# A change to a kernel

A Trainium2 kernel in Tile. Each change is traced through the code before it is run; then its result is given, and at the end why.

## The inputs

From the reference program:

~~~python
kernel_name = 'mk_xattn_ffn_d2_seqx_r4_e822e7'
~~~

The reference program's inputs, by name, type and shape:

~~~text
x: float32 [16, 512, 256]
ctx_1024: float32 [16, 64, 256]
mask_SxS2_bk0: bool [512, 64]
mask_BxS2_bk1: bool [16, 64]
L0_xattn_Wq: float32 [256, 256]
L0_xattn_bq: float32 [256]
L0_xattn_Wk: float32 [256, 256]
L0_xattn_bk: float32 [256]
L0_xattn_Wv: float32 [256, 256]
L0_xattn_bv: float32 [256]
L0_xattn_Wo: float32 [256, 256]
L0_xattn_bo: float32 [256]
L0_ffn_Wr: float32 [256, 8]
L0_ffn_br: float32 [8]
L0_ffn_W_up: float32 [4, 256, 682]
L0_ffn_b_up: float32 [4, 682]
L0_ffn_W_down: float32 [8, 682, 256]
L0_ffn_b_down: float32 [8, 256]
L1_xattn_wq: float32 [256, 256]
L1_xattn_bq: float32 [256]
L1_xattn_wk: float32 [256, 256]
L1_xattn_bk: float32 [256]
L1_xattn_wv: float32 [256, 256]
L1_xattn_bv: float32 [256]
L1_xattn_wo: float32 [256, 256]
L1_xattn_bo: float32 [256]
L1_ffn_Wg: float32 [8, 256, 256]
L1_ffn_Wu: float32 [8, 256, 256]
L1_ffn_Wd: float32 [8, 256, 256]
L1_ffn_Wr: float32 [256, 8]
L1_ffn_temperature: float32 [1]
~~~

## The kernel

This version passes the check below. Parts that the changes do not touch are left out, as marked.

~~~python
import math
from contextlib import ExitStack
import numpy as np
import concourse.bass as bass
import concourse.tile as tile
from concourse import mybir
from concourse.masks import make_identity
from concourse._compat import with_exitstack
F32 = mybir.dt.float32
F32R = mybir.dt.float32r
F16 = mybir.dt.float16
BF16 = mybir.dt.bfloat16
# ... lines 13 to 17 left out
PSUM = bass.MemoryType.PSUM
DRAM = bass.MemoryType.DRAM
P = 128
B, S, D = 16, 512, 256
SK = 64
H, HD = 16, 16
NP = H // 2
VW = 2 * HD + 2
NT = B * S
NJ = S // P
NC = D // P
NE = 8
CAP = NT // NE
# ... lines 31 to 34 left out
FLAST = FCH[-1][1]
ROW = D + NE
I1 = 256
EPS = 1e-5
NEG = -100000000.0
BIG = 1e30
# ... lines 41 to 46 stand in the diff
def bc(ap, axis, shape):
    return ap.unsqueeze(axis).to_broadcast(shape)
@with_exitstack
def xattn_moe_kernel(ctx: ExitStack, tc: tile.TileContext, a: dict, out: bass.AP):
    nc = tc.nc
    const = ctx.enter_context(tc.tile_pool(name="const", bufs=1))
    dram = ctx.enter_context(tc.tile_pool(name="dram", bufs=1, space=DRAM))
    x1_d = dram.tile([NT, D], F32, name="x1_d")
    h1_d = dram.tile([NT, ROW], F32, name="h1_d")
    w1_d = dram.tile([NE, P, 3 * 2 * NC * I1], F32, name="w1_d")
    k_d = [dram.tile([2, B, D, 2 * SK], F32, name=f"k_d{n}") for n in range(2)]
    q_d = [dram.tile([B, 2, D, S], F32, name=f"q_d{n}") for n in range(2)]
    nm_d = [dram.tile([B, 32, S], F32, name=f"nm_d{n}") for n in range(2)]
    ident = const.tile([P, P], F32, name="ident")
    make_identity(nc, ident)
    esh = const.tile([P, 1], F32, name="esh")
    nc.gpsimd.memset(esh, ESH)
    neg = const.tile([P, 1], F32, name="neg")
    nc.gpsimd.memset(neg, NEG)
    ones2 = const.tile([32, 2, SK], F32, name="ones2")
    nc.gpsimd.memset(ones2, 1.0)
    nc.gpsimd.affine_select(
        out=ones2, in_=ones2, pattern=[[-2, 2], [0, SK]], compare_op=ALU.is_ge,
        fill=0.0, base=0, channel_multiplier=1,
    )
    nc.gpsimd.affine_select(
        out=ones2, in_=ones2, pattern=[[2, 2], [0, SK]], compare_op=ALU.is_ge,
# ... lines 74 to 80 left out
    nc.vector.tensor_scalar(odd[:, 0:1], odd[:, 0:1], -1.0, 1.0, ALU.mult, ALU.add)
    users = {}
    def take(t, b):
        assert users.get(id(t)) is None, "still in use"
        users[id(t)] = b
    def leave(t):
        users[id(t)] = None
    def keyed(n, pool, nk, nv):
        lay[n]["kst"], lay[n]["vbd"] = [], []
        for i in range(nk):
            k = pool.tile([P, NP, 2 * SK], F32R, name=f"kst{i}")
            nc.vector.memset(k.bitcast(F32), 0.0)
            nc.vector.tensor_copy(
                k[KR:P], bc(ones2.rearrange("r i k -> r (i k)"), 1, [32, NP, 2 * SK])
            )
            lay[n]["kst"].append(k)
        for i in range(nv):
            v = pool.tile([P, NP, 3, VW], BF16, name=f"vbd{i}")
            nc.vector.memset(v, 0.0)
            nc.vector.memset(v[0:64, :, 0, HD : HD + 1], 1.0)
            nc.vector.memset(v[64:128, :, 0, VW - 1 : VW], 1.0)
            lay[n]["vbd"].append(v)
    lay = {}
    def layer(n, pool):
        w = {}
        for k in "qo":
            for s in "hl":
                w[k + s] = pool.tile([P, NC, D], F32R, name=f"w{k}{s}{n}")
        w["v3"] = pool.tile([P, B // 2, 3, D], BF16, name=f"v3{n}")
        w["bq"] = pool.tile([P, NC], F32, name=f"bq{n}")
        w["bo"] = pool.tile([P, D], F32, name=f"bo{n}")
        lay[n] = w
    def products(ps, pairs):
        last = len(pairs) - 1
        for i, ((lh, ll), (rh, rl)) in enumerate(pairs):
# ... lines 116 to 121 stand in the diff
        ve = wk.tile([P, NJ], F32, tag="ln_ve", name="ln_ve")
        rs = wk.tile([P, NJ], F32, tag="ln_rs", name="ln_rs")
        t = wk.tile([P, NJ], F32, tag="ln_t", name="ln_t")
        for j in range(NJ):
            nc.vector.bn_stats(st[:, j, :], x[:, j, :])
        for j in range(NJ):
            nc.vector.bn_aggr(mv[:, j, :], st[:, j, :])
        v = nc.vector
        v.tensor_scalar(ve, mv[:, :, 1], EPS, None, ALU.add)
        v.tensor_scalar(
            rs.bitcast(I32), ve.bitcast(I32), -0.5, float(0x5F3759DF), ALU.mult, ALU.add
        )
        for _ in range(3):
            v.scalar_tensor_tensor(t, rs, -0.5, rs, ALU.mult, ALU.mult)
            v.tensor_tensor(t, t, ve, ALU.mult)
            v.scalar_tensor_tensor(rs, t, 1.5, rs, ALU.add, ALU.mult)
        if act:
            v.scalar_tensor_tensor(t, mv[:, :, 0], -1.0, rs, ALU.mult, ALU.mult)
# ... lines 140 to 142 left out
                )
        else:
            for j in range(NJ):
                nc.vector.tensor_scalar(
                    h[:, j, :], x[:, j, :], mv[:, j, 0:1], rs[:, j : j + 1], ALU.subtract, ALU.mult
                )
# ... lines 149 to 170 stand in the diff
                for c in range(NC)
            ])
# ... lines 173 to 209 stand in the diff
                    nc.tensor.matmul(
                        sc[:, bass.ts(k, P)], lhsT=T[:KR, p, bass.ts(j, P)], rhs=kst[:KR, p, :],
                        start=True, stop=True,
                    )
# ... lines 214 to 229 stand in the diff
                ps[:32, bass.ts(j, P)], nm[:, j].rearrange("p i s q -> p (i s q)").bitcast(F32), ident
            )
        nmT = wk.tile([32, S], F32, tag="nmT", name="nmT")
        nc.scalar.copy(nmT, ps[:32, :])
        nc.sync.dma_start(out=nm_d[n][b], in_=nmT)
# ... lines 235 to 245 stand in the diff
            if n == 1:
                nc.vector.scalar_tensor_tensor(e, ps, 0.0, penT, ALU.min, ALU.add)
                nc.scalar.activation(e, e, AF.Exp, bias=esh)
            else:
# ... lines 250 to 312 stand in the diff
                    ((oT[0][:, 2 * k + c, :], oT[1][:, 2 * k + c, :]), (w["oh"][:, c, :], w["ol"][:, c, :]))
                    for c in range(NC)
# ... lines 315 to 323 stand in the diff
        nc.sync.dma_start(out=w["bq"], in_=a[f"bq{n}"])
        nc.vector.tensor_scalar(w["bq"], w["bq"], 0.25, None, ALU.mult)
        bk = sp.tile([P, NC], F32, name=f"bk{n}")
        nc.sync.dma_start(out=bk, in_=a[f"bk{n}"])
        bv = sp.tile([P, D], F32, name=f"bv{n}")
        nc.sync.dma_start(out=bv, in_=a[f"bv{n}"].partition_broadcast(P))
        cx = sp.tile([P, NC, B * SK], F32, tag="big", name="cx")
        nc.sync.dma_start(out=cx, in_=a["ctxT"].rearrange("(c p) k -> p c k", p=P))
        cT = [sp.tile([P, NC, B * SK], F32R, tag=f"cT{s}", name=f"cT{s}") for s in "hl"]
        def load(k, hi, lo, scale=1.0):
            t = sp.tile([P, NC, D], F32, tag="wst", name="wst", bufs=2)
            nc.sync.dma_start(out=t, in_=a[f"W{k}{n}"].rearrange("(c p) m -> p c m", p=P))
            nc.scalar.activation(hi, t, AF.Copy, scale=scale)
            nc.vector.scalar_tensor_tensor(lo, t, scale, hi, ALU.mult, ALU.subtract)
        wk_ = [sp.tile([P, NC, D], F32R, tag=f"wk{s}", name=f"wk{s}") for s in "hl"]
        wv_ = [sp.tile([P, NC, D], F32R, tag=f"wv{s}", name=f"wv{s}") for s in "hl"]
        load("k", *wk_)
        for c in range(NC):
            nc.scalar.copy(cT[0][:, c, :], cx[:, c, :])
            nc.vector.tensor_tensor(cT[1][:, c, :], cx[:, c, :], cT[0][:, c, :], ALU.subtract)
        load("q", w["qh"], w["ql"], 0.25)
        yield
        for m in range(NC):
            for half in range(2):
                cols = bass.ts(half, 512)
                ps = bank("k")
                products(ps, [
                    ((wk_[0][:, c, bass.ts(m, P)], wk_[1][:, c, bass.ts(m, P)]), (cT[0][:, c, cols], cT[1][:, c, cols]))
# ... lines 352 to 354 left out
                kf = sp.tile([P, 512], F32, tag="kf", name="kf", bufs=2)
                nc.scalar.activation(kf, ps, AF.Identity, bias=b1)
                kk = [sp.tile([P, 8, 2, SK], F32R, tag=f"kk{s}", name=f"kk{s}", bufs=2) for s in "hl"]
                for i in range(2):
                    o1 = odd[:, i : i + 1]
                    kv = kf.rearrange("p (b k) -> p b k", k=SK)
                    nc.scalar.activation(kk[0][:, :, i], kv, AF.Copy, scale=o1)
                    nc.vector.scalar_tensor_tensor(kk[1][:, :, i], kv, o1, kk[0][:, :, i], ALU.mult, ALU.subtract)
                for s in range(2):
                    nc.sync.dma_start(
                        out=k_d[n][s, bass.ts(half, 8), bass.ts(m, P)].rearrange("b p k -> p b k"),
                        in_=kk[s].rearrange("p b i k -> p b (i k)").bitcast(F32),
                    )
                yield
        load("v", *wv_)
        load("o", w["oh"], w["ol"])
        yield
        for t in range(B // 2):
            ps = bank("v")
            products(ps[:, :D], [
                ((cT[0][:, c, bass.ts(t, P)], cT[1][:, c, bass.ts(t, P)]), (wv_[0][:, c, :], wv_[1][:, c, :]))
                for c in range(NC)
            ])
            v = sp.tile([P, D], F32, tag="vv", name="vv", bufs=2)
            nc.vector.tensor_tensor(v, ps[:, :D], bv, ALU.add)
            nc.vector.tensor_copy(w["v3"][:, t, 0, :], v)
            nc.gpsimd.tensor_tensor(v, v, w["v3"][:, t, 0, :], ALU.subtract)
            nc.vector.tensor_copy(w["v3"][:, t, 1, :], v)
            nc.gpsimd.tensor_tensor(w["v3"][:, t, 2, :], v, w["v3"][:, t, 1, :], ALU.subtract)
            yield
    def copy_dve(o, i):
        nc.vector.tensor_copy(o, i)
    def copy_act(o, i):
        nc.scalar.copy(o, i)
    hp = ctx.enter_context(tc.tile_pool(name="hp", bufs=1))
    gates = hp.tile([P, NJ, NE, B], F32, name="gates")
    with tc.tile_pool(name="wa1", bufs=1) as w1, tc.tile_pool(name="pa", bufs=8, space=PSUM) as pa:
        stack = ctx.enter_context(ExitStack())
        def bank(name):
            return pa.tile([P, 512], F32, tag="bank", name=name)
        layer(0, w1)
        keyed(0, w1, 3, 2)
        with tc.tile_pool(name="setup0", bufs=1) as sp:
            for _ in prepare(0, sp, bank):
                pass
        wk = stack.enter_context(tc.tile_pool(name="wa", bufs=2))
        wr0 = w1.tile([P, NC, NE], F32, name="wr0")
        nc.sync.dma_start(out=wr0, in_=a["Wr0"].rearrange("(c p) e -> p c e", p=P))
# ... lines 403 to 426 stand in the diff
                    nc.tensor.matmul(
                        ps[:, bass.ts(j, NE)], lhsT=hT[:, c, bass.ts(j, P)], rhs=wr0[:, c, :],
                        start=(c == 0), stop=(c == NC - 1),
                    )
            z = wk.tile(sh, F32, tag="z", name="z")
            nc.vector.tensor_tensor(
                z, ps[:, : NJ * NE].rearrange("p (j e) -> p j e", e=NE), bc(br0, 1, sh), ALU.add
            )
            zs = wk.tile([P, NJ], F32, tag="zs", name="zs")
# ... lines 436 to 460 stand in the diff
            tc.tile_pool(name="pb", bufs=8, space=PSUM) as pb:
        def bank(name):
            return pb.tile([P, 512], F32, tag="bank", name=name)
        stackb = ctx.enter_context(ExitStack())
        grp = w1.tile([P, 8, 16], F32, name="grp")
# ... lines 466 to 474 left out
        bup = w1.tile([P, NE // 2, NF], F32, name="bup")
        nc.sync.dma_start(out=bup, in_=a["b_up"])
        def split_w(hi, lo, t):
            nc.scalar.copy(hi, t)
            nc.gpsimd.tensor_tensor(lo, t, hi, ALU.subtract)
        def load_up(g):
            w = [wp.tile([P, NC, F0], F32R, tag=f"wup{s}", name=f"wup{s}") for s in "hl"]
            for c in range(NC):
                t = wp.tile([P, F0], F32, tag="wst", name="wst")
                nc.sync.dma_start(out=t, in_=a["W_up"][g, bass.ts(c, P), :])
                split_w(w[0][:, c, :], w[1][:, c, :], t)
            return w
        def load_down(e):
            w = [wp.tile([P, NF, D], F32R, tag=f"wdn{s}", name=f"wdn{s}") for s in "hl"]
            full = (NF - 1) * FC
            t = wp.tile([P, NF, D], F32, tag="wst2", name="wst2", bufs=1)
# ... lines 491 to 501 left out
        posf = w1.tile([P, NJ, NE, B], F32, name="posf")
        with tc.tile_pool(name="tk", bufs=1) as tk, tc.tile_pool(name="setup1", bufs=1) as sp:
# ... lines 504 to 510 left out
            ps = bank("ps_g")
            for j in range(NJ):
                nc.tensor.transpose(ps[:, bass.ts(j, P)], gates[:, j].rearrange("p e b -> p (e b)"), ident)
            nc.vector.tensor_copy(v.rearrange("r p j -> r j p"), ps.rearrange("r (j p) -> r j p", j=NJ))
            v = v.rearrange("r p j -> r (p j)")
            def over_rows(m, x, name):
                t = bank(name)
                nc.tensor.matmul(t[:, 0:1], lhsT=m, rhs=x, start=True, stop=True)
                return t[:, 0:1]
            kv = prepare(1, sp, bank)
            thr = tk.tile([P, 1], I32, name="thr")
            nc.vector.memset(thr, 0)
            with tc.tile_pool(name="tk2", bufs=2) as t2:
                for bit in range(29, -1, -1):
                    cand = t2.tile([P, 1], I32, tag="cand", name="cand")
                    nc.vector.tensor_scalar(cand, thr, 1 << bit, None, ALU.bitwise_or)
                    ge = t2.tile([P, S], F32, tag="ge", name="ge")
                    cnt = t2.tile([P, 1], F32, tag="cnt", name="cnt")
                    nc.vector.tensor_scalar(
                        ge, v, cand.bitcast(F32), None, ALU.is_ge, ALU.add, accum_out=cnt
# ... lines 531 to 535 left out
                    if bit % 2 == 0:
                        next(kv, None)
            for _ in kv:
                pass
            thf = thr.bitcast(F32)
            gt = tk.tile([P, S], F32, name="gt")
            ngt = tk.tile([P, 1], F32, name="ngt")
            nc.vector.tensor_scalar(gt, v, thf, None, ALU.is_gt, ALU.add, accum_out=ngt)
            eq = tk.tile([P, S], F32, name="eq")
            nc.vector.tensor_scalar(eq, v, thf, None, ALU.is_equal)
            zero = tk.tile([P, S], F32, name="zero")
            nc.gpsimd.memset(zero, 0.0)
            run = tk.tile([P, S], F32, name="run")
            nc.vector.tensor_tensor_scan(run, eq, zero, 0.0, ALU.add, ALU.add)
            room = tk.tile([P, 1], F32, name="room")
            nc.vector.tensor_scalar(room, over_rows(same, ngt, "ps_gt"), -1.0, float(CAP), ALU.mult, ALU.add)
            nc.vector.tensor_tensor(room, room, over_rows(low, run[:, S - 1 : S], "ps_eq"), ALU.subtract)
            sel = tk.tile([P, S], F32, name="sel")
            nc.vector.scalar_tensor_tensor(sel, run, room, eq, ALU.is_le, ALU.mult)
            nc.vector.tensor_tensor(sel, sel, gt, ALU.add)
            run2 = tk.tile([P, S], F32, name="run2")
            nc.vector.tensor_tensor_scan(run2, sel, zero, 0.0, ALU.add, ALU.add)
            off = tk.tile([P, 1], F32, name="off")
            nc.vector.tensor_copy(off, over_rows(low, run2[:, S - 1 : S], "ps_off"))
            slot = tk.tile([P, P, NJ], F32, name="slot")
            nc.vector.scalar_tensor_tensor(
                slot.rearrange("r p j -> r (p j)"), run2, off, sel, ALU.add, ALU.mult
            )
            ps = bank("ps_s")
            for j in range(NJ):
                nc.tensor.transpose(ps[:, bass.ts(j, P)], slot[:, :, j], ident)
            nc.vector.tensor_copy(posf.rearrange("p j e b -> p (j e b)"), ps)
        flat = "p j e b -> p (j e b)"
        posi = w1.tile([P, NJ, NE, B], I32, name="posi")
        lo = w1.tile([P, NJ, NE, B], F16, name="lo")
        hi = w1.tile([P, NJ, NE, B], F16, name="hi")
        part = w1.tile([P, NJ * NE * B], I32, name="part")
# ... lines 573 to 577 left out
        iota = w1.tile([P, P], F16, name="iota")
# ... lines 579 to 586 left out
        blk = w1.tile([P, B], F32, name="blk")
        nc.gpsimd.iota(blk, [[4, B]], base=0, channel_multiplier=0, allow_small_or_imprecise_dtypes=True)
# ... lines 589 to 595 left out
        wk = stackb.enter_context(tc.tile_pool(name="wb", bufs=2))
        wm = stackb.enter_context(tc.tile_pool(name="wbm", bufs=1))
        def select(e):
# ... lines 599 to 626 left out
            idx = wk.tile([P, NS], I32, tag="idx", name="idx", bufs=3)
            nc.vector.scalar_tensor_tensor(idx, pid[:, :NS], 128.0, part, ALU.mult, ALU.add)
            toks = []
            for t in range(NS):
                tok = wk.tile([P, ROW], F32, tag="tok", name="tok", bufs=12)
                nc.gpsimd.indirect_dma_start(
                    out=tok, out_offset=None, in_=h1_d[:, :],
                    in_offset=bass.IndirectOffsetOnAxis(ap=idx[:, t : t + 1], axis=0),
                )
                toks.append(tok)
            return idx, toks
        mids = []
        for i in range(2):
# ... lines 640 to 643 left out
            mids.append((mh, ml))
        def split_expert(e):
            for i, k in enumerate(("Wg", "Wu", "Wd")):
# ... lines 647 to 653 left out
                nc.vector.scalar_tensor_tensor(w[:, 1], t, s, w[:, 0], ALU.mult, ALU.subtract)
# ... lines 655 to 658 left out
                yield
        def background():
            for e in range(NE):
                yield from split_expert(e)
        bg = background()
        chosen = {0: select(0)}
        for e in range(NE):
            if e + 1 < NE:
# ... lines 667 to 671 left out
            idx, toks = chosen.pop(e)
            wup, wdn = wups[g], wdns.pop(e)
            for half in range(CAP // 512):
                tT = [wk.tile([P, NC, 512], F32R, tag=f"tT{s}", name=f"tT{s}") for s in "hl"]
                for c in range(NC):
                    ps = bank("ps_tT")
                    for i in range(4):
                        nc.tensor.transpose(ps[:, bass.ts(i, P)], toks[4 * half + i][:, bass.ts(c, P)], ident)
                    split_ps(tT[0][:, c, :], tT[1][:, c, :], ps)
                mh, ml = mids[half]
                for f, (f0, fs) in enumerate(FCH):
                    ps = bank("ps_up")
# ... lines 684 to 687 left out
                    m = wk.tile([P, 512], F32, tag="m", name="m", bufs=3)
                    nc.scalar.activation(m[:fs], ps[:fs, :], AF.Silu, bias=bup[:fs, g, f : f + 1])
                    nc.scalar.copy(mh[:fs, f, :], m[:fs])
                    nc.vector.tensor_tensor(ml[:fs, f, :], m[:fs], mh[:fs, f, :], ALU.subtract)
                next(bg, None)
                for i in range(4):
                    t = 4 * half + i
                    ps = bank("ps_dn")
                    ks = [fs + 1 if f == NF - 1 else fs for f, (f0, fs) in enumerate(FCH)]
                    products(ps[:, :D], [
                        ((mh[:k, f, bass.ts(i, P)], ml[:k, f, bass.ts(i, P)]), (wdn[0][:k, f, :], wdn[1][:k, f, :]))
                        for f, k in enumerate(ks)
                    ])
                    y = wk.tile([P, D], F32, tag="y", name="y", bufs=4)
                    nc.vector.tensor_scalar(y, ps[:, :D], toks[t][:, D + e : D + e + 1], None, ALU.mult)
                    nc.gpsimd.indirect_dma_start(
                        out=x1_d[:, :],
                        out_offset=bass.IndirectOffsetOnAxis(ap=idx[:, t : t + 1], axis=0),
                        in_=y, in_offset=None, compute_op=ALU.add,
                    )
                next(bg, None)
        for _ in bg:
            pass
        stackb.close()
    with tc.tile_pool(name="wc", bufs=1) as wk, tc.tile_pool(name="wc1", bufs=1) as w1, \
            tc.tile_pool(name="pc", bufs=3, space=PSUM) as pc:
        def bank(name):
            return pc.tile([P, 512], F32, tag="bank", name=name)
        keyed(1, w1, 1, 1)
        wr16 = w1.tile([P, NC, 2 * NE], F32R, name="wr16")
        wrt = w1.tile([P, NC, NE], F32, name="wrt")
        nc.sync.dma_start(out=wrt, in_=a["Wr1"].rearrange("(c p) e -> p c e", p=P))
        nc.vector.tensor_copy(wr16[:, :, 0:NE], wrt)
        nc.vector.tensor_tensor(wr16[:, :, NE:], wrt, wr16[:, :, 0:NE], ALU.subtract)
        rtemp = w1.tile([P, 1], F32, name="rtemp")
        nc.sync.dma_start(out=rtemp, in_=a["temperature"].partition_broadcast(P))
        nc.vector.reciprocal(rtemp, rtemp)
        nc.vector.tensor_scalar(rtemp, rtemp, -1.0, None, ALU.mult)
        hq8 = w1.tile([P, NJ, SK], U8, name="hq8")
        nc.sync.dma_start(out=hq8, in_=a["mask_q"].rearrange("(p j) k -> p j k", j=NJ))
        hq = w1.tile([P, NJ, SK], F32, name="hq")
        nc.vector.tensor_scalar(hq, hq8, -1.0, 1.0, ALU.mult, ALU.add)
        hb8 = w1.tile([P, B, SK], U8, name="hb8")
# ... lines 731 to 734 left out
        hb = w1.tile([P, B, SK], BF16, name="hb")
        nc.vector.tensor_scalar(hb, hb8, -1.0, 1.0, ALU.mult, ALU.add)
        def hidden(wk, b):
            hi = wk.tile([P, NJ, SK], I32, tag="hid", name="hid")
            hf = wk.tile([P, NJ, SK], F32, tag="hidf", name="hidf")
            sh = [P, NJ, SK]
            nc.vector.tensor_tensor(hf, hq, bc(hb[:, b, :], 1, sh), ALU.max)
# ... lines 742 to 744 left out
            nc.vector.tensor_scalar(al, al, BIG, -BIG, ALU.mult, ALU.add)
            pen = wk.tile([P, NJ, 2, SK], F32, tag="pen", name="pen")
            for i in range(2):
                nc.gpsimd.tensor_tensor(pen[:, :, i, :], hf, bc(al, 2, sh), ALU.mult)
            return hi, pen
        before = w1.tile([P, NE, NE], F32, name="before")
        nc.gpsimd.memset(before, 1.0)
        nc.gpsimd.affine_select(
            out=before, in_=before, pattern=[[1, NE], [-1, NE]], compare_op=ALU.is_gt,
            fill=0.0, base=0, channel_multiplier=0,
# ... lines 755 to 761 stand in the diff
            nc.vector.tensor_scalar(inh, z, rtemp, 80.0, ALU.mult, ALU.min)
            nc.scalar.activation(inh, inh, AF.Exp)
            nc.vector.tensor_scalar(inh, inh, 1.0, None, ALU.add)
            nc.vector.reciprocal(inh, inh)
            zone = small("r_zone")
            nc.vector.tensor_scalar(zone, inh, GOLDEN_UPPER, None, ALU.is_le)
            nc.vector.scalar_tensor_tensor(zone, inh, GOLDEN_LOWER, zone, ALU.is_ge, ALU.mult)
            dist = small("r_dist")
            nc.vector.tensor_scalar(dist, inh, GOLDEN_CENTER, None, ALU.subtract)
            nc.vector.scalar_tensor_tensor(dist, dist, -1.0, dist, ALU.mult, ALU.max)
            wt = wk.tile(sh, F32, tag="r_w", name="r_w", bufs=2)
            nc.scalar.activation(wt, dist, AF.Exp, scale=-1.0 / 0.1)
# ... lines 774 to 787 stand in the diff
            sums = small("r_sum", [P, NJ])
            def normalise(t):
                nc.vector.tensor_reduce(sums, t, AX.X, ALU.add)
                nc.vector.tensor_scalar(sums, sums, 1e-8, None, ALU.max)
# ... lines 792 to 821 stand in the diff
                nc.tensor.matmul(
                    ps[:NE, :], lhsT=wr16[:, c, :NE], rhs=hT[1][:, c, :], start=False, stop=(c == NC - 1)
# ... lines 824 to 830 stand in the diff
            zv = ps[:, : NJ * 2 * NE].rearrange("p (j s e) -> p s j e", s=2, e=NE)
# ... lines 832 to 839 stand in the diff
            nc.sync.dma_start(
                out=w.rearrange("p m s c i -> p (m s c i)").bitcast(F32), in_=w1_d[e]
# ... lines 842 to 863 stand in the diff
                        js = bass.ts(2 * jj + k, P)
                        products(ps[:, bass.ts(k, D)], [
                            ((hh[i][0][:, js], hh[i][1][:, js]), (w[:, 2, 0, i, :], w[:, 2, 1, i, :]))
                            for i in range(NC)
                        ])
                    for k in range(2):
                        j = 2 * jj + k
                        nc.vector.scalar_tensor_tensor(
# ... lines 872 to 878 stand in the diff
                    gu = []
                    for m in range(2):
                        ps = pc.tile([P, 512], F32, tag="gu", name="gu", bufs=3)
                        products(ps, [
                            ((w[:, m, 0, c, bass.ts(i, P)], w[:, m, 1, c, bass.ts(i, P)]), (hT[0][:, c, :], hT[1][:, c, :]))
                            for c in range(NC)
                        ])
                        gu.append(ps)
                    th = wk.tile([P, S], F32, tag="th", name="th", bufs=2)
                    nc.scalar.activation(th, gu[0], AF.Tanh, scale=0.5)
                    nc.vector.scalar_tensor_tensor(th, th, 1.0, gu[0], ALU.add, ALU.mult)
                    nc.vector.tensor_tensor(th, th, gu[1], ALU.mult)
                    hs = [wk.tile([P, S], F32R, tag=f"hh{s}", name=f"hh{s}", bufs=4) for s in "hl"]
# ... lines 892 to 906 stand in the diff
def kernel(**inputs):
    import concourse.bacc as bacc
    from concourse.bass_utils import run_bass_kernel_spmd
    i = {k: np.asarray(v) for k, v in inputs.items()}
    host = {
        "x": i["x"],
        "ctxT": i["ctx_1024"].reshape(B * SK, D).T,
# ... lines 914 to 916 left out
    for n in range(2):
        for k in "qkvo":
            host[f"W{k}{n}"] = i[f"L0_xattn_W{k}"] if n == 0 else i[f"L1_xattn_w{k}"].T
# ... lines 920 to 923 left out
    bup = np.zeros((NE // 2, P, NF), np.float32)
    for f, (f0, fs) in enumerate(FCH):
# ... lines 926 to 935 left out
    out = nc.dram_tensor("out_0", (B, S, D), F32, kind="ExternalOutput").ap()
# ... lines 937 to 940 left out
~~~

## The check

Each version is built for the chip and then run in the instruction-level simulator with its race detector on. The run must end, and the outputs must be finite and agree with the reference within bounds. A version can fail by a data race, a semaphore race, a deadlock, NaN or inf, wrong values, a read of memory that it has not written, or a refusal by the build. The simulator fills memory that was never written with NaN and refuses most reads of bytes that still belong to an earlier tile. Tile gives a tile its slot at its first write; tiles of one tag take their slots in the order in which the code first writes them, while other ready work may be reordered; a deadlock over slots is found when the kernel is built. The race detector takes semaphore waits and drains, with what follows from them, as order. Queue order serves between TensorE's matmuls and transposes, except in the row-tile case below; on another engine it does not order a compute instruction's write after an earlier compute instruction's read, whatever the distance. It also counts as data races, when nothing orders them, two engines on one PSUM bank and 32-partition quadrant, reads included; two matmuls from different row tiles of one tiling mode into one bank and quadrant; and two Pool instructions in which different Q7 cores both read or both write the same 16 partitions, the cores being counted from each operand's start partition. A wait on an engine's compute instruction covers its earlier compute instructions. Most reads of SBUF or PSUM bytes last written under another tensor's name are refused, padding included.

## Change 1, to the kernel above

~~~diff
--- before.py
+++ after.py
@@ -41,6 +41,17 @@
 KR = 96
 KM = 4
 ESH = 15 * math.log(2.0)
+LAG1, START1 = 80, 126
+TIMES1 = {
+    "ln": (17, 1), "hT": (25, 1), "q": (29, 2), "kst": (32, 1), "sc": (43, 1.5), "pen": (55, 1), "nm": (58, 1),
+    "vbd": (65, 1), "sT": (66, 1.5), "av": (81, 1.5), "ln2": (96, 1), "h2T": (106, 1), "zT": (111, 1), "z": (114, 1),
+    "route": (117, 2),
+}
+LAG0 = 19
+TIMES0 = {
+    "ln": (4, 1), "hT": (12, 1), "q": (16, 1), "kst": (19, 1), "sc": (27, 1), "nm": (38, 1), "vbd": (44, 1),
+    "sT": (45, 1), "av": (57, 1), "ln2": (68, 1), "h2T": (75, 1), "r": (79, 1),
+}
 GOLDEN_CENTER = 1.0 / math.e
 GOLDEN_LOWER = 0.5 - math.log(4.0 / 3.0)
 GOLDEN_UPPER = 0.5
@@ -116,6 +127,14 @@
             nc.tensor.matmul(ps, lhsT=lh, rhs=rl, start=(i == 0), stop=False)
             nc.tensor.matmul(ps, lhsT=ll, rhs=rh, start=False, stop=False)
             nc.tensor.matmul(ps, lhsT=lh, rhs=rh, start=False, stop=(i == last))
+    def clock(times):
+        now = [0]
+        def at(name, i=0):
+            t0, step = times[name]
+            while now[0] < t0 + i * step:
+                now[0] += 1
+                yield True
+        return at
     def layernorm(wk, x, h, act):
         st = wk.tile([P, NJ, 6], F32, tag="ln_st", name="ln_st")
         mv = wk.tile([P, NJ, 2], F32, tag="ln_mv", name="ln_mv")
@@ -149,22 +168,23 @@
     def split_ps(hi, lo, ps):
         nc.scalar.copy(hi, ps)
         nc.vector.tensor_tensor(lo, ps, hi, ALU.subtract)
-    def attention(n, b, wk, bank, acc, opt):
+    def attention(n, b, wk, bank, acc, opt, at):
         w = lay[n]
+        kst, vbd = w["kst"][b % len(w["kst"])], w["vbd"][b % len(w["vbd"])]
+        yield from at("ln")
         h = wk.tile([P, NJ, D], F32, tag="h", name="h", bufs=1)
         layernorm(wk, acc, h, opt["act"])
         nc.gpsimd.tensor_tensor(acc, acc, bc(w["bo"], 1, [P, NJ, D]), ALU.add)
-        for _ in range(opt["gaps"][0]):
-            yield
         hT = [wk.tile([P, NC, S], F32R, tag=f"hT{s}", name=f"hT{s}", bufs=1) for s in "hl"]
         for c in range(NC):
+            yield from at("hT", c)
             ps = bank("hT")
             for j in range(NJ):
                 nc.tensor.transpose(ps[:, bass.ts(j, P)], h[:, j, bass.ts(c, P)], ident)
             split_ps(hT[0][:, c, :], hT[1][:, c, :], ps)
-            yield
         q = [wk.tile([P, NC, S], F32R, tag=f"q{s}", name=f"q{s}", bufs=1) for s in "hl"]
         for m in range(NC):
+            yield from at("q", m)
             ps = bank("q")
             products(ps, [
                 ((w["qh"][:, c, bass.ts(m, P)], w["ql"][:, c, bass.ts(m, P)]), (hT[0][:, c, :], hT[1][:, c, :]))
@@ -173,37 +193,25 @@
             bq = w["bq"][:, m : m + 1]
             nc.scalar.activation(q[0][:, m, :], ps, AF.Identity, bias=bq)
             nc.vector.scalar_tensor_tensor(q[1][:, m, :], ps, bq, q[0][:, m, :], ALU.add, ALU.subtract)
-            if m == NC - 1:
-                for s in range(2):
-                    nc.sync.dma_start(
-                        out=q_d[n][b, s].rearrange("(m p) t -> p m t", p=P), in_=q[s].bitcast(F32)
-                    )
-            yield
+        for s in range(2):
+            nc.sync.dma_start(out=q_d[n][b, s].rearrange("(m p) t -> p m t", p=P), in_=q[s].bitcast(F32))
         T = wk.tile([P, NP, S], F32R, tag="T", name="T", bufs=opt["T"])
-        kst, vbd = w["kst"][b % len(w["kst"])], w["vbd"][b % len(w["vbd"])]
+        for i, s in enumerate((0, 1, 0)):
+            nc.sync.dma_start(
+                out=T[bass.ts(i, 32)].bitcast(F32), in_=q_d[n][b, s].rearrange("(q r) t -> r q t", r=32)
+            )
+        yield from at("kst")
         take(kst, b)
         for i, s in enumerate((0, 0, 1)):
             nc.sync.dma_start(
                 out=kst[bass.ts(i, 32)].bitcast(F32), in_=k_d[n][s, b].rearrange("(q r) k -> r q k", r=32)
             )
-        for i, s in enumerate((0, 1, 0)):
-            nc.sync.dma_start(
-                out=T[bass.ts(i, 32)].bitcast(F32), in_=q_d[n][b, s].rearrange("(q r) t -> r q t", r=32)
-            )
-        hidden, penT = None, None
-        if n == 1:
-            hidden, pen = opt["hidden"](wk, b)
-            ps = bank("pen")
-            for j in range(NJ):
-                nc.tensor.transpose(ps[:, bass.ts(j, P)], pen[:, j].rearrange("p i k -> p (i k)"), ident)
-            penT = wk.tile([P, S], F32, tag="penT", name="penT")
-            nc.scalar.copy(penT, ps)
-        for _ in range(opt["gaps"][1]):
-            yield
+        hidden = opt["hidden"](wk, b) if n == 1 else None
         mx = wk.tile([P, NJ, H], F32, tag="mx", name="mx")
         nm = wk.tile([P, NJ, 2, 2, NP], F32R, tag="nm", name="nm")
         for j in range(NJ):
             for g in range(2):
+                yield from at("sc", 2 * j + g)
                 sc = bank("sc")
                 for k in range(4):
                     p = 4 * g + k
@@ -214,16 +222,26 @@
                 scv = sc.rearrange("p (h k) -> p h k", k=SK)
                 if n == 1:
                     nc.vector.copy_predicated(
-                        scv, bc(hidden[:, j, :], 1, [P, 8, SK]), bc(neg, 2, [P, 8, SK])
+                        scv, bc(hidden[0][:, j, :], 1, [P, 8, SK]), bc(neg, 2, [P, 8, SK])
                     )
                 nc.vector.tensor_reduce(mx[:, j, bass.ts(g, 8)], scv, AX.X, ALU.max)
-                yield
         for i in range(2):
             m = mx.rearrange("p j (q i) -> p i j q", i=2)[:, i]
             nc.vector.tensor_scalar(nm[:, :, i, 0, :], m, -1.0, None, ALU.mult)
         for i in range(2):
             m = mx.rearrange("p j (q i) -> p i j q", i=2)[:, i]
             nc.vector.scalar_tensor_tensor(nm[:, :, i, 1, :], m, -1.0, nm[:, :, i, 0, :], ALU.mult, ALU.subtract)
+        penT = None
+        if n == 1:
+            yield from at("pen")
+            ps = bank("pen")
+            for j in range(NJ):
+                nc.tensor.transpose(
+                    ps[:, bass.ts(j, P)], hidden[1][:, j].rearrange("p i k -> p (i k)"), ident
+                )
+            penT = wk.tile([P, S], F32, tag="penT", name="penT")
+            nc.scalar.copy(penT, ps)
+        yield from at("nm")
         ps = bank("nm")
         for j in range(NJ):
             nc.tensor.transpose(
@@ -235,11 +253,16 @@
         nc.sync.dma_start(
             out=T[KR : KR + KM].bitcast(F32), in_=nm_d[n][b].rearrange("(r q) t -> r q t", q=NP)
         )
-        for _ in range(opt["gaps"][2]):
-            yield
-        eh = wk.tile([P, NP, S], F16, tag="eh", name="eh")
-        el = wk.tile([P, NP, S], F16, tag="el", name="el")
+        yield from at("vbd")
+        take(vbd, b)
+        rows = bass.ts(b % 2, SK)
+        vsrc = w["v3"][rows, b // 2].rearrange("k t (q i d) -> k i q t d", i=2, d=HD)
+        nc.vector.tensor_copy(vbd[0:64, :, :, 0:HD], vsrc[:, 0])
+        nc.vector.tensor_copy(vbd[64:128, :, :, HD + 1 : VW - 1], vsrc[:, 1])
+        eh = wk.tile([P, NP, S], F16, tag="eh", name="eh", bufs=opt["e"])
+        el = wk.tile([P, NP, S], F16, tag="el", name="el", bufs=opt["e"])
         for p in range(NP):
+            yield from at("sT", p)
             ps = bank("sT")
             nc.tensor.matmul(ps, lhsT=kst[: KR + KM, p, :], rhs=T[: KR + KM, p, :], start=True, stop=True)
             e = wk.tile([P, S], F32, tag="e", name="e", bufs=3)
@@ -250,63 +273,54 @@
                 nc.scalar.activation(e, ps, AF.Exp, bias=esh)
             opt["copy_e"](eh[:, p, :], e)
             nc.gpsimd.tensor_tensor(el[:, p, :], e, eh[:, p, :], ALU.subtract)
-            if p == 4:
-                take(vbd, b)
-                rows = bass.ts(b % 2, SK)
-                vsrc = w["v3"][rows, b // 2].rearrange("k t (q i d) -> k i q t d", i=2, d=HD)
-                nc.vector.tensor_copy(vbd[0:64, :, :, 0:HD], vsrc[:, 0])
-                nc.vector.tensor_copy(vbd[64:128, :, :, HD + 1 : VW - 1], vsrc[:, 1])
-            yield
         leave(kst)
-        yield
-        for jj in range(NJ // 2):
-            o = wk.tile([P, 2, D], F32, tag="o", name="o")
-            for k in range(2):
-                j = 2 * jj + k
-                js = bass.ts(j, P)
-                ov = o[:, k, :].rearrange("p (h d) -> p h d", d=HD)
-                if opt["wide"]:
-                    for g in range(2):
-                        av = bank("av")[:, : 4 * 3 * VW].rearrange("p (q w) -> p q w", q=4)
-                        for i in range(4):
-                            p = 4 * g + i
-                            vb = vbd[:, p].rearrange("k t w -> k (t w)")
-                            nc.tensor.matmul(av[:, i], lhsT=eh[:, p, js], rhs=vb, start=True, stop=False)
-                            nc.tensor.matmul(
-                                av[:, i, : 2 * VW], lhsT=el[:, p, js], rhs=vb[:, : 2 * VW], start=False, stop=True
-                            )
-                        avv = av.rearrange("p q (t i d) -> p t q i d", t=3, i=2)
-                        rc = wk.tile([P, 8], F32, tag="rc", name="rc")
-                        og = ov[:, bass.ts(g, 8), :]
-                        og4 = og.rearrange("p (q i) d -> p q i d", i=2)
-                        nc.vector.reciprocal(rc.rearrange("p (q i) -> p q i", i=2), avv[:, 0, :, :, HD])
-                        nc.vector.tensor_copy(og4, avv[:, 2, :, :, :HD])
-                        nc.vector.tensor_tensor(og4, avv[:, 1, :, :, :HD], og4, ALU.add)
-                        nc.vector.tensor_tensor(og4, avv[:, 0, :, :, :HD], og4, ALU.add)
-                        nc.vector.tensor_tensor(og, og, bc(rc, 2, [P, 8, HD]), ALU.mult)
-                        yield
-                else:
-                    av = bank("av")
-                    for p in range(NP):
-                        terms = [(eh, 2), (el, 1), (eh, 1), (el, 0), (eh, 0)]
-                        for i, (t, v) in enumerate(terms):
-                            nc.tensor.matmul(
-                                av[:, bass.ts(p, VW)], lhsT=t[:, p, js], rhs=vbd[:, p, v, :],
-                                start=(i == 0), stop=(i == len(terms) - 1),
-                            )
-                    avv = av[:, : H * (HD + 1)].rearrange("p (h d) -> p h d", d=HD + 1)
-                    rc = wk.tile([P, H], F32, tag="rc", name="rc")
-                    nc.vector.reciprocal(rc, avv[:, :, HD])
-                    nc.vector.tensor_tensor(ov, avv[:, :, 0:HD], bc(rc, 2, [P, H, HD]), ALU.mult)
-                    yield
-            yield
+        os = [wk.tile([P, 2, D], F32, tag="o", name="o", bufs=2) for _ in range(NJ // 2)]
+        def values(j):
+            js = bass.ts(j, P)
+            ov = os[j // 2][:, j % 2, :].rearrange("p (h d) -> p h d", d=HD)
+            if opt["wide"]:
+                for g in range(2):
+                    av = bank("av")[:, : 4 * 3 * VW].rearrange("p (q w) -> p q w", q=4)
+                    for i in range(4):
+                        p = 4 * g + i
+                        vb = vbd[:, p].rearrange("k t w -> k (t w)")
+                        nc.tensor.matmul(av[:, i], lhsT=eh[:, p, js], rhs=vb, start=True, stop=False)
+                        nc.tensor.matmul(
+                            av[:, i, : 2 * VW], lhsT=el[:, p, js], rhs=vb[:, : 2 * VW], start=False, stop=True
+                        )
+                    avv = av.rearrange("p q (t i d) -> p t q i d", t=3, i=2)
+                    rc = wk.tile([P, 8], F32, tag="rc", name="rc", bufs=2)
+                    og = ov[:, bass.ts(g, 8), :]
+                    og4 = og.rearrange("p (q i) d -> p q i d", i=2)
+                    nc.vector.reciprocal(rc.rearrange("p (q i) -> p q i", i=2), avv[:, 0, :, :, HD])
+                    nc.vector.tensor_copy(og4, avv[:, 2, :, :, :HD])
+                    nc.vector.tensor_tensor(og4, avv[:, 1, :, :, :HD], og4, ALU.add)
+                    nc.vector.tensor_tensor(og4, avv[:, 0, :, :, :HD], og4, ALU.add)
+                    nc.vector.tensor_tensor(og, og, bc(rc, 2, [P, 8, HD]), ALU.mult)
+            else:
+                av = bank("av")
+                for p in range(NP):
+                    terms = [(eh, 2), (el, 1), (eh, 1), (el, 0), (eh, 0)]
+                    for i, (t, v) in enumerate(terms):
+                        nc.tensor.matmul(
+                            av[:, bass.ts(p, VW)], lhsT=t[:, p, js], rhs=vbd[:, p, v, :],
+                            start=(i == 0), stop=(i == len(terms) - 1),
+                        )
+                avv = av[:, : H * (HD + 1)].rearrange("p (h d) -> p h d", d=HD + 1)
+                rc = wk.tile([P, H], F32, tag="rc", name="rc", bufs=2)
+                nc.vector.reciprocal(rc, avv[:, :, HD])
+                nc.vector.tensor_tensor(ov, avv[:, :, 0:HD], bc(rc, 2, [P, H, HD]), ALU.mult)
+        oTs = {}
+        def turned(jj):
             ps = bank("oT")
             for k in range(2):
                 for c in range(NC):
-                    nc.tensor.transpose(ps[:, bass.ts(2 * k + c, P)], o[:, k, bass.ts(c, P)], ident)
-            oT = [wk.tile([P, 2 * NC, P], F32R, tag=f"oT{s}", name=f"oT{s}") for s in "hl"]
+                    nc.tensor.transpose(ps[:, bass.ts(2 * k + c, P)], os[jj][:, k, bass.ts(c, P)], ident)
+            oT = [wk.tile([P, 2 * NC, P], F32R, tag=f"oT{s}", name=f"oT{s}", bufs=2) for s in "hl"]
             split_ps(oT[0].rearrange("p a t -> p (a t)"), oT[1].rearrange("p a t -> p (a t)"), ps)
-            yield
+            oTs[jj] = oT
+        def projected(jj):
+            oT = oTs.pop(jj)
             ps = bank("o")
             for k in range(2):
                 products(ps[:, bass.ts(k, D)], [
@@ -315,9 +329,13 @@
                 ])
             av2 = acc[:, 2 * jj : 2 * jj + 2, :].rearrange("p j d -> p (j d)")
             nc.vector.tensor_tensor(av2, ps, av2, ALU.add)
-            if jj == NJ // 2 - 1:
+        for i, (f, x) in enumerate((
+            (values, 0), (values, 1), (values, 2), (turned, 0), (values, 3), (projected, 0), (turned, 1), (projected, 1)
+        )):
+            yield from at("av", i)
+            f(x)
+            if i == 4:
                 leave(vbd)
-            yield
     def prepare(n, sp, bank):
         w = lay[n]
         nc.sync.dma_start(out=w["bo"], in_=a[f"bo{n}"].partition_broadcast(P))
@@ -403,24 +421,24 @@
         br0 = w1.tile([P, NE], F32, name="br0")
         nc.sync.dma_start(out=br0, in_=a["br0"].partition_broadcast(P))
         sh = [P, NJ, NE]
-        opt0 = {"act": True, "copy_e": copy_act, "wide": False, "T": 3, "gaps": (2, 6, 5)}
+        opt0 = {"act": True, "copy_e": copy_act, "wide": False, "T": 2, "e": 2}
         def block(b):
+            at = clock(TIMES0)
             acc = wk.tile([P, NJ, D], F32, tag="acc", name="acc", bufs=5)
             nc.sync.dma_start(out=acc, in_=a["x"][b].rearrange("(p j) d -> p j d", j=NJ))
-            yield from attention(0, b, wk, bank, acc, opt0)
+            yield from attention(0, b, wk, bank, acc, opt0, at)
+            yield from at("ln2")
             nc.sync.dma_start(out=x1_d[bass.ts(b, S), :].rearrange("(p j) d -> p j d", j=NJ), in_=acc)
             h1 = wk.tile([P, NJ, ROW], F32, tag="h1", name="h1", bufs=1)
             layernorm(wk, acc, h1[:, :, 0:D], True)
-            yield
-            yield
-            yield
             hT = wk.tile([P, NC, S], F32, tag="h1T", name="h1T", bufs=1)
             for c in range(NC):
+                yield from at("h2T", c)
                 ps = bank("h1T")
                 for j in range(NJ):
                     nc.tensor.transpose(ps[:, bass.ts(j, P)], h1[:, j, bass.ts(c, P)], ident)
                 nc.scalar.copy(hT[:, c, :], ps)
-                yield
+            yield from at("r")
             ps = bank("r")
             for j in range(NJ):
                 for c in range(NC):
@@ -436,25 +454,18 @@
             nc.vector.tensor_reduce(zs, z, AX.X, ALU.max)
             nc.gpsimd.tensor_tensor(z, z, bc(zs, 2, sh), ALU.subtract)
             nc.scalar.activation(z, z, AF.Exp)
-            yield
             zr = wk.tile([P, NJ], F32, tag="zr", name="zr")
             nc.vector.tensor_reduce(zr, z, AX.X, ALU.add)
             nc.vector.reciprocal(zr, zr)
             nc.gpsimd.tensor_tensor(h1[:, :, D:ROW], z, bc(zr, 2, sh), ALU.mult)
             nc.gpsimd.tensor_tensor(gates[:, :, :, b], z, bc(zr, 2, sh), ALU.mult)
             nc.sync.dma_start(out=h1_d[bass.ts(b, S), :].rearrange("(p j) d -> p j d", j=NJ), in_=h1)
-            yield
-        def pipeline(gens, lag):
-            active, tick = [], 0
-            gens = list(gens)
-            while gens or active:
-                if gens and tick % lag == 0:
-                    active.append(gens.pop(0))
-                for g in list(active):
-                    if next(g, "end") == "end":
-                        active.remove(g)
-                tick += 1
-        pipeline([block(b) for b in range(B)], 12)
+        active, todo, tick = [], [block(b) for b in range(B)], 0
+        while todo or active:
+            if todo and tick % LAG0 == 0:
+                active.append(todo.pop(0))
+            active = [g for g in active if next(g, None) is not None]
+            tick += 1
         stack.close()
     layer(1, ctx.enter_context(tc.tile_pool(name="lay1", bufs=1)))
     with tc.tile_pool(name="wb1", bufs=1) as w1, tc.tile_pool(name="wbw", bufs=2) as wp, \
@@ -755,7 +766,7 @@
         )
         sh = [P, NJ, NE]
         sh4 = [P, NJ, NE, NE]
-        def routing(z):
+        def routing(z, at):
             def small(name, shape=sh):
                 return wk.tile(shape, F32, tag=name, name=name)
             inh = small("r_inh")
@@ -774,14 +785,14 @@
             fb = small("r_fb")
             nc.scalar.activation(fb, dist, AF.Exp, scale=-1.0 / 0.3)
             nc.gpsimd.tensor_tensor(wt, wt, zone, ALU.mult)
-            yield
+            yield from at("route", 0)
             c1, c2 = small("r_c1", sh4), small("r_c2", sh4)
             other, own = bc(fb, 2, sh4), bc(fb, 3, sh4)
             nc.vector.tensor_tensor(c1, other, own, ALU.is_gt)
             nc.vector.tensor_tensor(c2, other, own, ALU.is_equal)
             nc.gpsimd.tensor_tensor(c2, c2, bc(before, 1, sh4), ALU.mult)
             nc.gpsimd.tensor_tensor(c1, c1, c2, ALU.add)
-            yield
+            yield from at("route", 1)
             rank = small("r_rank")
             nc.vector.tensor_reduce(rank, c1, AX.X, ALU.add)
             nc.vector.scalar_tensor_tensor(fb, rank, 1.5, fb, ALU.is_lt, ALU.mult)
@@ -792,30 +803,31 @@
                 nc.vector.reciprocal(sums, sums)
                 nc.vector.tensor_tensor(t, t, bc(sums, 2, sh), ALU.mult)
             normalise(fb)
-            yield
+            yield from at("route", 2)
             none = small("r_none", [P, NJ])
             nc.vector.tensor_reduce(none, wt, AX.X, ALU.add)
             nc.vector.tensor_scalar(none, none, 1e-8, None, ALU.is_lt)
             nc.vector.tensor_tensor(fb, fb, bc(none, 2, sh), ALU.mult)
             nc.vector.tensor_tensor(wt, wt, fb, ALU.add)
             normalise(wt)
-            yield
             return wt
-        opt1 = {"act": False, "copy_e": copy_act, "wide": True, "hidden": hidden, "T": 1, "gaps": (2, 6, 5)}
+        opt1 = {"act": False, "copy_e": copy_act, "wide": True, "hidden": hidden, "T": 1, "e": 1}
         def attended(b, res):
             acc = wk.tile([P, NJ, D], F32, tag="acc", name="acc", bufs=3)
             nc.sync.dma_start(out=acc, in_=x1_d[bass.ts(b, S), :].rearrange("(p j) d -> p j d", j=NJ))
-            yield from attention(1, b, wk, bank, acc, opt1)
-            h3 = wk.tile([P, NJ, D], F32, tag="h", name="h3")
+            at = clock(TIMES1)
+            yield from attention(1, b, wk, bank, acc, opt1, at)
+            yield from at("ln2")
+            h3 = wk.tile([P, NJ, D], F32, tag="h", name="h3", bufs=1)
             layernorm(wk, acc, h3, False)
-            yield
             hT = [wk.tile([P, NC, S], F32R, tag=f"h3T{s}", name=f"h3T{s}", bufs=2) for s in "hl"]
             for c in range(NC):
+                yield from at("h2T", c)
                 ps = bank("h3T")
                 for j in range(NJ):
                     nc.tensor.transpose(ps[:, bass.ts(j, P)], h3[:, j, bass.ts(c, P)], ident)
                 split_ps(hT[0][:, c, :], hT[1][:, c, :], ps)
-                yield
+            yield from at("zT")
             ps = bank("zT")
             for c in range(NC):
                 nc.tensor.matmul(ps[: 2 * NE, :], lhsT=wr16[:, c, :], rhs=hT[0][:, c, :], start=(c == 0), stop=False)
@@ -824,7 +836,7 @@
                 )
             zT = wk.tile([2 * NE, S], F32, tag="zT", name="zT")
             nc.scalar.copy(zT, ps[: 2 * NE, :])
-            yield
+            yield from at("z")
             ps = bank("z")
             for j in range(NJ):
                 nc.tensor.transpose(ps[:, bass.ts(j, 2 * NE)], zT[:, bass.ts(j, P)], ident[: 2 * NE, : 2 * NE])
@@ -832,8 +844,7 @@
             z = wk.tile(sh, F32, tag="z", name="z")
             nc.vector.tensor_copy(z, zv[:, 1])
             nc.vector.tensor_tensor(z, zv[:, 0], z, ALU.add)
-            yield
-            wt = yield from routing(z)
+            wt = yield from routing(z, at)
             res[b] = (acc, hT, wt)
         def weights(e):
             w = wk.tile([P, 3, 2, NC, I1], F32R, tag="wexp", name="wexp", bufs=2)
@@ -842,22 +853,27 @@
             )
             return w
         res = {}
-        for _ in attended(0, res):
-            pass
-        NSTEP = 66
+        todo, active = list(range(B)), []
+        tick = [-START1]
+        def advance(k):
+            stop = tick[0] + k
+            while tick[0] < stop:
+                while todo and tick[0] >= LAG1 * todo[0] - START1:
+                    active.append(attended(todo.pop(0), res))
+                active[:] = [g for g in active if next(g, None) is not None]
+                tick[0] += 1
+        advance(START1)
         w = weights(0)
         for b in range(B):
+            while b not in res:
+                advance(1)
             acc, hT, wt = res.pop(b)
-            nxt = attended(b + 1, res) if b + 1 < B else iter(())
-            state = [0.0]
-            def advance(k):
-                state[0] += k
-                while state[0] >= 1:
-                    state[0] -= 1
-                    next(nxt, None)
-            pend = None
-            def down(pend):
-                hh, w, e = pend
+            due = [LAG1 * b]
+            def step(k):
+                due[0] += k * LAG1 / (NE * 6)
+                if due[0] > tick[0]:
+                    advance(due[0] - tick[0])
+            def down(hh, w, e):
                 for jj in range(NJ // 2):
                     ps = pc.tile([P, 512], F32, tag="dn", name="dn", bufs=2)
                     for k in range(2):
@@ -872,7 +888,8 @@
                             acc[:, j, :], ps[:, bass.ts(k, D)], wt[:, j, e : e + 1], acc[:, j, :],
                             ALU.mult, ALU.add,
                         )
-                    advance(NSTEP / 32)
+                    step(1)
+            pend = None
             for e in range(NE):
                 hh = []
                 for i in range(NC):
@@ -892,15 +909,13 @@
                     nc.scalar.copy(hs[0], th)
                     nc.gpsimd.tensor_tensor(hs[1], th, hs[0], ALU.subtract)
                     hh.append(hs)
-                    advance(NSTEP / 32)
+                    step(2)
                 if pend is not None:
-                    down(pend)
+                    down(*pend)
                 pend = (hh, w, e)
                 if e + 1 < NE or b + 1 < B:
                     w = weights((e + 1) % NE)
-            down(pend)
-            for _ in nxt:
-                pass
+            down(*pend)
             nc.sync.dma_start(out=out[b].rearrange("(p j) d -> p j d", j=NJ), in_=acc)
 def _columns(v):
     return np.ascontiguousarray(np.asarray(v).reshape(NC, P).T)
~~~

### Trace

1. The hunks in order.
- Constants: `LAG1, START1 = 80, 126`, `LAG0 = 19`, and the tables `TIMES1` and `TIMES0`.
- `clock`: a per-generator counter that yields until a named time.
- `attention`: fixed gaps become `at(...)`. The T loads move before `take(kst, b)`, the pen transposes move after `sc`, and the `vbd` fill moves before the sT loop. Tags whose `bufs` the change touches: `T`, `eh`, `el`, and `o`, `rc`, `oT*` with `bufs=2`.
- Values, turned and projected become closures, run in the order v0, v1, v2, t0, v3, p0, t1, p1.
- Layer 0: `opt0` has T 2, and the `pipeline` function becomes an inline loop with lag 19.
- `routing`: its first three yields become `at("route", i)`, and the one before `return wt` is deleted.
- Layer 1: `opt1` has `"e": 1`, `h3` keeps tag `h` with `bufs=1`, and a global `advance` lets several `attended` generators run at once.
- FFN loop: `advance(NSTEP / 32)` becomes `step(1)` or `step(2)`.

2. Clock meaning. `while now[0] < t0 + i * step: now[0] += 1; yield True`. Call 0 leaves now at 1, and call 16 leaves it at 17 and yields. Call 17 passes `at("ln")` of layer 1. Code marked t therefore runs at call index t, or at the next integer for a fractional time. The generator's finish gives None, which removes it from `active`, while a yield gives True. This bookkeeping is sound.

3. Layer 0: do shared tiles and asserts hold at lag 19?
- `kst` is taken at 19 and left after sT 7, at 52. Three tiles exist, so the next owner comes at 19 + 57 = 76.
- `vbd` is taken at 44 and left at i == 4, at 61. Two tiles give the next take at 82.
- T (2 slots) is written at 17 and read to 52; block b+2 writes it at 55.
- `h` (1 slot) runs 4 to 13, next at 23. `hT` runs 12 to 17, next at 31. `q` runs 16 to 17, next at 35.
- `eh`/`el` (2 slots) run 45 to 61, next at 83. `o` (two tiles per block, 2 slots) runs 57 to 63, next at 76.
- `acc` (5 slots) runs 0 to 68, next at 95. `h1` (1 slot) runs 68 to 79, next at 87.
Every predecessor's last access comes earlier in code order than the successor's first write, so no slot cycle arises here.

4. Reordered values and projections. `oTs[0]` is set by (turned, 0) at i=3 and popped at i=5; `oTs[1]` is set at i=6 and popped at i=7. `os[0]` is filled by v0 and v1 before t0, and `os[1]` by v2 and v3 before t1. `leave(vbd)` comes at i=4, which is v3, the last reader. The data order is right.

5. DRAM round trip. T rows 0 to 95 come from `q_d` after both `q` halves are stored, and rows 96 to 99 from `nm_d` before sT. The T loads moved earlier, but still follow the `q_d` stores in code, and Tile tracks that dependency. The sc matmuls read `T[:KR]` and `kst[:KR]`, both written by then.

6. Layer 1 asserts at lag 80. `kst` (one tile) is taken at 32 and left at 66 + 10.5, so 77; the next take is at 112. `vbd` is taken at 65 and left at 87; next at 145. T (1 slot) runs 31 to 77, next at 111. `eh`/`el` run 66 to 87, next at 146. `acc` (3 slots) lives to about 206 and its slot is reused at 240. `h3T*` (2 slots) start at 106 and live to about 206; b+2 writes at 266. These close on the numbers.

7. Layer 1, tag `h`. Two tiles of one pool use it: `h = wk.tile(..., tag="h", name="h", bufs=1)` in `attention`, and `h3 = wk.tile(..., tag="h", name="h3", bufs=1)` in `attended`. `attended` passes its own `wk` (pool `wc`) into `attention`, so both share a single slot. For one batch, `h` spans 17 to 26 and `h3` spans 96 to 107. Question: where does batch b+1's `h` fall? Its local 17 is b's local 97, and its hT steps 25 and 26 are b's 105 and 106. In b's time:
- 96: `layernorm(wk, acc, h3, False)` writes h3(b).
- 97: `layernorm(wk, acc, h, opt["act"])` of b+1 writes h(b+1).
- 105: b+1 does `ps = bank("hT")` and transposes h(b+1), c=0.
- 106: b does `ps = bank("h3T")` and transposes h3(b), c=0; then b+1 does c=1.
- 107: b does h3T, c=1, the last reader of h3(b).
The single slot passes h3(b) to h(b+1) in that order, so h(b+1)'s first write must wait for readers that stand later in the code.

8. Can reordering rescue this? The scheduler could run h3(b)'s transposes ahead of the blocked layernorm if nothing tied them to it. Both use `pc.tile([P, 512], F32, tag="bank", ...)`, and tiles of one tag are first written in code order. The hT(b+1) c=0 bank, at 105, precedes the h3T(b) c=0 bank, at 106. The former's first write is a transpose reading h(b+1). The chain is: h(b+1) write waits for release of h3(b); release waits for h3T transposes; those wait for their turn in tag `bank` behind the hT(b+1) tile; that tile's first write waits for h(b+1). The cycle is closed, whatever the three slots of `bank` hold.

9. When is it met? `advance(START1)` runs ticks -126 to -1. Batch 0 starts at -126 and batch 1 at 80 - 126 = -46, which is batch 0's local 80. Batch 0's 96 to 107 are ticks -30 to -19, inside this first advance. The old code drained one batch's `attended` before the next began, so h3's readers always preceded the next `h`. The overlap is new.

10. Remaining places. `down(*pend)` now steps 1 twice per call and `hh` steps 2 per i, so 6 per expert and 48 per batch, giving 80 ticks. That agrees with `LAG1 / (NE * 6)`. PSUM stays at 3 + 3 + 2 = 8 banks. `o` and `oT*` gain about 6 KiB in `wc`; the total cannot be formed from the printed lines.

11. Forecast. The `h` slot cycle in layer 1 is fixed by the code order and occurs for batches 0 and 1 on every schedule. It should be found over slots when the kernel is built. A space refusal is only a possibility. Deadlock is expected.

Verdict before the run: it deadlocks (chance of passing: 6 in 100).

### Result

The version deadlocked.

~~~text
DeadlockException: Deadlock detected!
Tile wexp_13654 (needed by I-13655, InstDMACopy from kernel.py::851) is waiting for a slot of tag 'wexp' (without tag= or offset=, a tile's tag is its name) of pool 'wc' (bufs=2); all of that tag's slots are held by wexp_13470, wexp_13551.
Tile acc_14954 (needed by I-14955, InstDMACopy from kernel.py::817) is waiting for a slot of tag 'acc' (without tag= or offset=, a tile's tag is its name) of pool 'wc' (bufs=3); all of that tag's slots are held by acc_12875, acc_13102, acc_13853.
Tile hid_14391 (needed by I-14394, InstTensorCopy from kernel.py::753) is waiting for a slot of tag 'hid' (without tag= or offset=, a tile's tag is its name) of pool 'wc' (bufs=1); all of that tag's slots are held by hid_13397.
Tile hidf_15493 (needed by I-15494, InstTensorTensor from kernel.py::752) is waiting for a slot of tag 'hidf' (without tag= or offset=, a tile's tag is its name) of pool 'wc' (bufs=1); all of that tag's slots are held by hidf_14392.
Tile pen_14398 (needed by I-14399, InstTensorTensor from kernel.py::759) is waiting for a slot of tag 'pen' (without tag= or offset=, a tile's tag is its name) of pool 'wc' (bufs=1); all of that tag's slots are held by pen_13404.
Tile h_13301 (needed by I-13326, InstTensorScalarPtr from kernel.py::165) is waiting for a slot of tag 'h' (without tag= or offset=, a tile's tag is its name) of pool 'wc' (bufs=1); all of that tag's slots are held by h3_13270.
If the tiles on a line above must be live at the same time, raise bufs= for their tag or give some of them another tag.
  line 952, in kernel: with tile.TileContext(nc) as tc:
~~~

## Trying a fix

Steps 7 and 8 found this: h_13301, written at kernel.py::165, waits for tag 'h' of pool 'wc' (bufs=2 by default, bufs=1 for the tag), held by h3_13270. The repair must keep `h` and `h3` apart in code order; retiming `ln` and `hT` adds no tile bytes.

~~~diff
--- before.py
+++ after.py
@@ -44,5 +44,5 @@
 LAG1, START1 = 80, 126
 TIMES1 = {
-    "ln": (17, 1), "hT": (25, 1), "q": (29, 2), "kst": (32, 1), "sc": (43, 1.5), "pen": (55, 1), "nm": (58, 1),
+    "ln": (5, 1), "hT": (13, 1), "q": (29, 2), "kst": (32, 1), "sc": (43, 1.5), "pen": (55, 1), "nm": (58, 1),
     "vbd": (65, 1), "sT": (66, 1.5), "av": (81, 1.5), "ln2": (96, 1), "h2T": (106, 1), "zT": (111, 1), "z": (114, 1),
     "route": (117, 2),
~~~

Batch b+1 now uses `h` at b's 85 to 94, before `h3` at 96 to 107; the next `h` comes at 165. `hT` lives from 13 to 31 and returns at 93, so its single slot holds. The other waiting tags have last readers before their next writers. The remaining risk is the unknown SBUF total after the larger `o` and `oT`, or a race that the deadlock hid. Chance of passing: 85 in 100.

The patched version passed the check.

The run confirms that the patched version builds without deadlock and passes in the simulator; it was not run on a chip. The patch cures the fault and keeps the overlap, but `h` and `h3` still share one slot, which only the times keep apart. `hT` is held longer, from 13 to 31. The cause's "(bufs=2 by default" is false: `wc` is opened with `bufs=1`. The "must" in the sentence on the repair is too strict: the message also offers more `bufs` or another tag. Either would let `h` and `h3` be live together for 4 KiB more per partition.

## Why change 1 failed

The rule, as the check states it: tiles of one tag are first written in code order. It follows that where the last reader of one tile stands in the code before the first write of the next, a single slot makes only a wait on earlier code, which alone closes no cycle. Before the change, `for _ in nxt: pass` drained one batch's `attended` before the next was created, which kept `h3`'s readers ahead of the next `h`.

On a chip. The build stops while the instructions are being ordered, so no program exists and nothing reaches a chip.

The trace in hindsight. Steps 7 and 8 decided it. Recounted, 96, 97, 105, 106 and 107 hold for the failing version, as do ticks -30 to -19 and the 80-tick batch. Step 8's `bank` link is reasoning from the printed tag; of that cycle the message shows only the wait for tag `h`. The pass of the patched version settles the space doubt of step 10, since the patch adds no tile bytes: the larger `o` and `oT` fit. The step 6 numbers also stand there, as only the times of `ln` and `hT` change.

To carry over. When a change overlaps batches that used to run one after another, lay each batch's first write and last read of every tag on one time line, counting the tag's slots and including tiles of different names that share a tag. Then check that the last readers of the tile whose slot is reused do not wait on the new tile, whether directly or through the write order of another tag, such as a PSUM one.
